# A change to a kernel

A Trainium2 kernel in raw Bass for eight cores. Each change is traced through the code before it is run; then its result is given, and at the end why.

## The inputs

From the reference program:

~~~python
kernel_name = 'mk_flamingo_gated_d4_seqx_r8_5a6b1c'
~~~

The reference program's inputs, by name, type and shape, before any split over the cores:

~~~text
x: float32 [8, 56, 256]
ctx_2048: float32 [8, 1500, 256]
mask_BxS2_ik0: int32 [8, 1500]
mask_BxS2_bf1: bool [8, 1500]
g_xattn: float32 [4]
g_ffn: float32 [4]
L0_xattn_Wq: float32 [256, 256]
L0_xattn_bq: float32 [256]
L0_xattn_Wk: float32 [256, 256]
L0_xattn_bk: float32 [256]
L0_xattn_Wv: float32 [256, 256]
L0_xattn_bv: float32 [256]
L0_xattn_Wo: float32 [256, 256]
L0_xattn_bo: float32 [256]
L0_xattn_ln_gamma: float32 [256]
L0_xattn_ln_beta: float32 [256]
L0_xattn_residual_scale: float32 []
L0_ffn_w_gate_router: float32 [8, 256]
L0_ffn_w_gate_proj: float32 [8, 96, 256]
L0_ffn_w_up_proj: float32 [8, 96, 256]
L0_ffn_w_down_proj: float32 [8, 256, 96]
L1_xattn_Wq: float32 [256, 256]
L1_xattn_Wk: float32 [256, 64]
L1_xattn_Wv: float32 [256, 64]
L1_xattn_Wo: float32 [256, 256]
L1_ffn_gate_w: float32 [32, 256]
L1_ffn_Wg: float32 [32, 96, 256]
L1_ffn_Wu: float32 [32, 96, 256]
L1_ffn_Wd: float32 [32, 256, 96]
L2_xattn_Wq: float32 [256, 256]
L2_xattn_Wg: float32 [256, 256]
L2_xattn_bg: float32 [256]
L2_xattn_Wkv: float32 [512, 256]
L2_xattn_Wo: float32 [256, 256]
L2_ffn_W_router: float32 [256, 8]
L2_ffn_We_gate: float32 [8, 256, 176]
L2_ffn_We_up: float32 [8, 256, 176]
L2_ffn_We_down: float32 [8, 176, 256]
L2_ffn_Ws_gate: float32 [256, 352]
L2_ffn_Ws_up: float32 [256, 352]
L2_ffn_Ws_down: float32 [352, 256]
L3_xattn_Wq: float32 [256, 256]
L3_xattn_bq: float32 [256]
L3_xattn_Wkv: float32 [256, 512]
L3_xattn_bkv: float32 [512]
L3_xattn_Wp: float32 [256, 256]
L3_xattn_bp: float32 [256]
L3_ffn_wa: float32 [256, 16]
L3_ffn_rg: float32 [16, 256, 128]
L3_ffn_rgb: float32 [16, 128]
L3_ffn_rw1: float32 [16, 256, 128]
L3_ffn_rb1: float32 [16, 128]
L3_ffn_rw2: float32 [16, 128, 256]
L3_ffn_rb2: float32 [16, 256]
L3_ffn_sg: float32 [2, 256, 128]
L3_ffn_sgb: float32 [2, 128]
L3_ffn_sw1: float32 [2, 256, 128]
L3_ffn_sb1: float32 [2, 128]
L3_ffn_sw2: float32 [2, 128, 256]
L3_ffn_sb2: float32 [2, 256]
~~~

## The kernel

This version passes the check below. Parts that the changes do not touch are left out, as marked.

~~~python
import math
import numpy as np
import concourse.bass as bass
from concourse import mybir
from contextlib import ExitStack
FP32 = mybir.dt.float32
BF16 = mybir.dt.bfloat16
# ... lines 8 to 13 stand in the diff
XY_AXES = mybir.AxisListType.XY
N_CORES = 8
B, S, D = 8, 56, 256
TP = 64
P2 = 2 * TP
T = 1500
KP, KN = 125, 12
KC = 500
H, HD = 16, 16
KT = D // 128
EPS_LN = 1e-5
ROUND = 12582912.0
BANK = 512
def wait(engine, semaphore, value):
    if value > 0:
        engine.wait_ge(semaphore, value)
# ... lines 30 to 34 left out
    def sb(self, name, shape, dt=FP32):
        return (self.region or self.kept).enter_context(self.nc.sbuf_tensor(name, shape, dt))
    def sem(self, name):
        return self.kept.enter_context(self.nc.semaphore(name))
    def link(self, instruction):
        self.dve_steps += 1
        instruction.then_inc(self.dve_step, 1)
        self.nc.vector.wait_ge(self.dve_step, self.dve_steps)
# ... lines 43 to 48 left out
        self.P, self.name, self.stack = P, name, ExitStack()
    def sb(self, name, shape, dt=FP32):
        return self.stack.enter_context(self.P.nc.sbuf_tensor(f"{self.name}_{name}", shape, dt))
    def free(self):
        self.stack.close()
class Setup:
    def __init__(self, P):
        self.P = P
        P.x, P.xn = P.sb("x", [P2, D]), P.sb("xn", [P2, D])
        P.xnT = P.sb("xnT", [128, KT, P2])
        P.norm_stats, P.norm_mean_var = P.sb("norm_stats", [P2, 6]), P.sb("norm_mean_var", [P2, 2])
        P.norm_var_eps, P.norm_sd, P.norm_rstd = P.sb("norm_var_eps", [P2, 1]), P.sb("norm_sd", [P2, 1]), P.sb("norm_rstd", [P2, 1])
        P.ident, P.pair_sum = P.sb("ident", [128, 128]), P.sb("pair_sum", [128, 128])
        P.ident16 = P.sb("ident16", [128, 128], BF16)
        P.consts = P.sb("consts", [128, 8 + 32 + 2 + 1])
        P.head_mask, P.iota, P.half_mask, P.row3 = P.consts[:, 0:8], P.consts[:, 8:40], P.consts[:, 40:42], P.consts[:, 42:43]
        P.table_trials = P.sb("table_trials", [1, 32])
        self.raw = P.sb("raw_gates", [128, 9])
        P.gates = P.sb("gates", [128, 9])
        P.x_loaded, P.consts_loaded = P.sem("x_loaded"), P.sem("consts_loaded")
        P.ident16_ready, P.gates_done = P.sem("ident16_ready"), P.sem("gates_done")
        P.ctx_loaded = P.sem("ctx_loaded")
        P.x_done, P.dve_step = P.sem("x_done"), P.sem("dve_step")
        P.norm_var, P.norm_std, P.norm_xn = P.sem("norm_var"), P.sem("norm_std"), P.sem("norm_xn")
        P.norm_turned, P.xnT_ready = P.sem("norm_turned"), P.sem("xnT_ready")
    def sync(self, sp):
        P = self.P
        sp.dma_start(P.ctxT[:], P.dram["own_ctxT"].rearrange("(c p) t -> p c t", p=128)).then_inc(P.ctx_loaded, 16)
        sp.dma_start(P.x[:], P.dram["x"]).then_inc(P.x_loaded, 16)
        sp.dma_start(P.ident[:], P.dram["ident"]).then_inc(P.consts_loaded, 16)
# ... lines 79 to 82 left out
        P = self.P
        act.wait_ge(P.consts_loaded, 4 * 16)
        P.nc.scalar.activation(P.gates[:, 0:8], self.raw[:, 0:8], ACT.Tanh).then_inc(P.gates_done, 1)
    def vector(self, dve):
        P, nc = self.P, self.P.nc
        dve.wait_ge(P.consts_loaded, 4 * 16)
        nc.vector.tensor_scalar(P.gates[:, 8:9], self.raw[:, 8:9], 0.0, 0.3, ALU.max, ALU.min)
        nc.vector.tensor_copy(P.ident16[:], P.ident[:]).then_inc(P.ident16_ready, 1)
        dve.wait_ge(P.gates_done, 1)
        dve.wait_ge(P.x_loaded, 16)
        nc.vector.tensor_scalar(P.x[:], P.x[:], 0.0, None, ALU.add).then_inc(P.x_done, 1)
        dve.wait_ge(P.x_done, 1)
class Norm:
    def __init__(self, P, stage):
        self.P, self.n = P, stage + 1
        self.turned = [P.ps[:, 7 - c, 0:P2] for c in range(KT)]
    def vector(self, dve):
        P, nc, n = self.P, self.P.nc, self.n
# ... lines 101 to 103 left out
        nc.vector.tensor_scalar(P.norm_var_eps[:], P.norm_mean_var[:, 1:2], EPS_LN, None, ALU.add).then_inc(P.norm_var, 1)
# ... lines 105 to 108 left out
        nc.vector.tensor_copy(P.xnT[:, 0, :], self.turned[0]).then_inc(P.xnT_ready, 1)
# ... lines 110 to 113 left out
        P, nc, n = self.P, self.P.nc, self.n
# ... lines 115 to 118 left out
    def copy(self, act):
        P, nc, n = self.P, self.P.nc, self.n
        act.wait_ge(P.norm_turned, n)
        nc.scalar.activation(P.xnT[:, 1, :], self.turned[1], ACT.Copy).then_inc(P.xnT_ready, 1)
    def tensor(self, pe):
        P, nc, n = self.P, self.P.nc, self.n
# ... lines 125 to 130 left out
class Weights:
# ... lines 132 to 134 left out
        self.P, self.early_pairs = P, early_pairs
        P.weights = self
        self.early = [self.slot(r) for r in range(self.SHARED)]
        self.late = list(self.early)
        P.w_loaded = [P.sem(f"w_loaded{r}") for r in range(self.EARLY_RING)]
        P.up_done, P.down_done = P.sem("up_done"), P.sem("down_done")
    def slot(self, r):
        sb = self.P.sb
# ... lines 143 to 147 left out
        self.keys, self.x3 = keys, x3
# ... lines 149 to 160 left out
    def sync(self, sp, ffn):
        P = self.P
        for i in range(ffn.n // 2):
# ... lines 164 to 166 left out
            if g >= self.early_pairs:
                through = max(self.early_pairs, g - self.LATE_RING + 1)
                if r == self.SHARED:
                    sp.wait_ge(self.keys.row_ready, 1)
                elif r == self.SHARED + 1:
                    sp.wait_ge(self.x3.score_done, self.x3.EARLY_FREE)
# ... lines 173 to 177 left out
class Ffn:
    UP_BANKS, LEAD = (0, 1, 7, 5), 2
    UP_RING = len(UP_BANKS)
    def __init__(self, P, k, first, E, n, F, routing, per, biased=False):
        self.P, self.k, self.first, self.E, self.n, self.F = P, k, first, E, n, F
# ... lines 183 to 185 left out
        sb = lambda name, shape, dt=FP32: P.sb(f"f{k}_{name}", shape, dt)
# ... lines 187 to 189 left out
        if k == 0:
            P.ffn_loaded = P.sem("ffn_loaded")
            P.router_done, P.logits_ready, P.exp_ready = P.sem("router_done"), P.sem("logits_ready"), P.sem("exp_ready")
            P.act_done, P.h_done, P.turn_done, P.hT_done = P.sem("act_done"), P.sem("h_done"), P.sem("turn_done"), P.sem("hT_done")
# ... lines 194 to 196 left out
            P.act_g, P.h, P.hT, P.acc = P.sb("act_g", [P2, 2, 128]), P.sb("h", [P2, 2, 128]), P.sb("hT", [128, 2, P2]), P.sb("acc", [P2, D])
# ... lines 198 to 201 left out
        self.act_g, self.h, self.hT, self.acc = P.act_g[:, :, 0:F], P.h[:, :, 0:F], P.hT[0:F], P.acc
# ... lines 203 to 207 left out
        self.turn_ps = [P.ps[0:F, 2 + b, 0:P2] for b in range(2)]
# ... lines 209 to 211 left out
        P, k = self.P, self.k
# ... lines 213 to 216 left out
    def tensor(self, pe):
        P, nc, F, k = self.P, self.P.nc, self.F, self.k
# ... lines 219 to 239 left out
        def turn(i):
# ... lines 241 to 243 left out
            nc.tensor.transpose(self.turn_ps[i % 2], self.h[:, i % 2, :], P.ident[:]).then_inc(P.turn_done, 1)
# ... lines 245 to 252 left out
        for i in range(self.n // 2 + self.LEAD + 1):
            if i < self.n // 2:
                up(i)
            if i == 1 and self.biased:
                pe.wait_ge(P.wT_wanted, 1)
                nc.tensor.transpose(self.wT_ps, self.w_blk[:], P.ident[:]).then_inc(P.wT_done, 1)
# ... lines 259 to 265 left out
        nc.tensor.matmul(self.comb_ps, P.pair_sum[:], self.acc[:], start=True, stop=True).then_inc(P.comb_done, 1)
    def scalar(self, act):
        P, nc, F, k = self.P, self.P.nc, self.F, self.k
# ... lines 269 to 271 left out
        if self.routing == "softmax_of_top":
            nc.scalar.activation(self.share[:, 1:2], self.share[:, 0:1], ACT.Exp).then_inc(P.exp_ready, 1)
        elif self.routing == "sigmoid":
            nc.scalar.activation(self.probs[:], self.logits[:], ACT.Sigmoid).then_inc(P.exp_ready, 1)
        else:
            nc.scalar.activation(self.probs[:], self.logits[:], ACT.Exp).then_inc(P.exp_ready, 1)
        P.load_table(gate_function)
        def gate(i):
# ... lines 280 to 282 left out
            nc.scalar.activation(self.act_g[:, i % 2, :], self.up_ps[i % self.UP_RING][:, 0:F], gate_function).then_inc(P.act_done, 1)
        def take(i):
            g = self.first + i
            act.wait_ge(P.turn_done, g + 1)
            wait(act, P.down_done, g - 1)
            nc.scalar.activation(self.hT[:, i % 2, :], self.turn_ps[i % 2], ACT.Copy).then_inc(P.hT_done, 1)
# ... lines 289 to 293 left out
    def vector(self, dve):
        P, nc, E, k, link = self.P, self.P.nc, self.E, self.k, self.P.link
        self.norm.vector(dve)
        self.route(dve)
        for i in range(self.n // 2):
            g = self.first + i
            dve.wait_ge(P.act_done, g + 1)
            wait(dve, P.turn_done, g - 1)
            nc.vector.scalar_tensor_tensor(self.h[:, i % 2, :], self.up_ps[i % self.UP_RING][:, self.F:2 * self.F], self.w_pair[:, i:i + 1],
                                           self.act_g[:, i % 2, :], ALU.mult, ALU.mult).then_inc(P.h_done, 1)
        dve.wait_ge(P.down_done, self.first + self.n // 2)
        nc.vector.tensor_copy(self.acc[:], self.acc_ps).then_inc(P.acc_ready, 1)
        dve.wait_ge(P.comb_done, k + 1)
        delta = self.comb_ps
        if self.biased:
            dve.wait_ge(P.acc_ready, k + 1)
            link(nc.vector.tensor_tensor(self.acc[:], self.comb_ps, P.xn[:], ALU.add))
            delta = self.acc[:]
        nc.vector.scalar_tensor_tensor(P.x[:], delta, P.gates[:, 4 + k:5 + k], P.x[:], ALU.mult, ALU.add).then_inc(P.x_done, 1)
    def route(self, dve):
        P, nc, E, k, link = self.P, self.P.nc, self.E, self.k, self.P.link
# ... lines 315 to 362 left out
        by_copy = self.w_blk[:].rearrange("p (i t) -> p i t", t=2)
# ... lines 364 to 369 left out
class Xattn0:
    HH, VW, NB, RING = 8, 32, 4, 3
    def __init__(self, P):
        self.P = P
        self.norm = Norm(P, 0)
        sb, sem = lambda name, *a: P.sb("x0_" + name, *a), lambda name: P.sem("x0_" + name)
# ... lines 376 to 384 left out
        self.score_done, self.clip_done, self.exp_done, self.pv_done = sem("score_done"), sem("clip_done"), sem("exp_done"), sem("pv_done")
        self.num_done, self.den_done, self.taken, self.o_done = sem("num_done"), sem("den_done"), sem("taken"), sem("o_done")
        self.var_ready, self.std_ready = sem("var_ready"), sem("std_ready")
        self.score_ps = [P.ps[:, 3 + 2 * p:5 + 2 * p, :] for p in range(2)]
        self.out_ps = P.ps[:, 7, :]
    N_LOADS = 10
    def allocate(self):
        P = self.P
# ... lines 393 to 398 left out
        self.num, self.den, self.rden, self.unit = (s.sb(n, [128, self.NB * S]) for n in ("num", "den", "rden", "unit"))
        self.oT = s.sb("oT", [128, self.NB, TP])
        self.delta = s.sb("delta", [P2, D])
# ... lines 402 to 415 left out
        last = u - self.RING
# ... lines 417 to 420 left out
    def tensor(self, pe, next_layer):
        P, nc = self.P, self.P.nc
# ... lines 423 to 443 left out
        def scores(n):
# ... lines 445 to 448 left out
            last.then_inc(self.score_done, 1)
        def weigh(n):
            pe.wait_ge(self.exp_done, n + 1)
            for head in range(H):
                g, k = head % self.NB, head // self.NB
                last = nc.tensor.matmul(self.out_ps[self.VW * g:self.VW * (g + 1), k * S:(k + 1) * S], self.v[:, n, head, :],
                                        self.probs[n % 2][:, head // self.HH, head % self.HH, :], start=(n == 0), stop=(n == KN - 1),
                                        skip_group_check=True)
            last.then_inc(self.pv_done, 1)
# ... lines 458 to 477 left out
        P, nc = self.P, self.P.nc
# ... lines 479 to 483 left out
    def gpsimd(self, pool):
        P, nc = self.P, self.P.nc
        nc.gpsimd.memset(self.v[:, :, :, HD:self.VW], 0.0).then_inc(self.v_fill, 1)
        pool.wait_ge(self.v_fill, 1)
        nc.gpsimd.memset(self.v[:, :, :, HD:HD + 1], 1.0).then_inc(self.v_fill, 1)
# ... lines 489 to 494 left out
    def scalar(self, act, next_layer):
        P, nc = self.P, self.P.nc
# ... lines 497 to 505 left out
        for h in range(2):
            act.wait_ge(self.q_done, h + 1)
            nc.scalar.activation(self.qT[:, h, :], self.score_ps[h][:, 0, 0:S], ACT.Identity, bias=self.bq[:, h:h + 1]).then_inc(self.q_ready, 1)
        act.wait_ge(self.scale_ready, 1)
        for n in range(KN):
            act.wait_ge(self.clip_done, n + 1)
            wait(act, self.pv_done, n - 1)
            nc.scalar.activation(self.probs[n % 2][:], self.clipped[n % 2][:], ACT.Exp, bias=self.ebias[:, n:n + 1],
                                 scale=self.escale[:, n:n + 1]).then_inc(self.exp_done, 1)
# ... lines 515 to 519 left out
    def vector(self, dve, keys):
        P, nc, link = self.P, self.P.nc, self.P.link
# ... lines 522 to 528 left out
        nc.vector.tensor_scalar(self.ebias[:], self.keep[:], -1.0, 50.0, ALU.add, ALU.mult).then_inc(self.scale_ready, 1)
# ... lines 530 to 535 left out
        for n in range(KN):
            dve.wait_ge(self.score_done, n + 1)
            wait(dve, self.exp_done, n - 1)
            nc.vector.tensor_scalar(self.clipped[n % 2][:].rearrange("p h a q -> p h (a q)"), self.score_ps[n % 2][0:KP, :, 0:self.HH * S], -200.0, 200.0,
                                    ALU.max, ALU.min).then_inc(self.clip_done, 1)
        dve.wait_ge(self.pv_done, KN)
        nc.vector.tensor_copy(self.num[:], self.out_ps[:, 0:self.NB * S]).then_inc(self.num_done, 1)
# ... lines 543 to 549 left out
        nc.vector.tensor_tensor(self.oT[:, :, 0:S], self.num[:].rearrange("p (k q) -> p k q", q=S),
                                self.unit[:].rearrange("p (k q) -> p k q", q=S), ALU.mult).then_inc(self.taken, 1)
        delta = self.delta
# ... lines 553 to 557 left out
        nc.vector.tensor_scalar(self.var_eps[:], self.mean_var[:, 1:2], EPS_LN, None, ALU.add).then_inc(self.var_ready, 1)
# ... lines 559 to 563 left out
        nc.vector.scalar_tensor_tensor(P.x[:], delta[:], P.gates[:, 0:1], P.x[:], ALU.mult, ALU.add).then_inc(P.x_done, 1)
class Xattn1:
    G, HG, GD, VW, MASKED = 4, 4, 64, 32, -2.0 ** 100
    PAIRS = 8
    N_LOADS = 7
    def __init__(self, P):
        self.P = P
        self.norm = Norm(P, 2)
        sb, sem = lambda name, *a: P.sb("x1_" + name, *a), lambda name: P.sem("x1_" + name)
# ... lines 573 to 579 left out
        self.score_done, self.max_done, self.exp_done, self.probs_ready = sem("score_done"), sem("max_done"), sem("exp_done"), sem("probs_ready")
        self.turn_done, self.turned, self.pv_done, self.out_taken, self.o_done = (
            sem("turn_done"), sem("turned"), sem("pv_done"), sem("out_taken"), sem("o_done"))
        self.score_ps = [P.ps[:, 3 * p:3 * p + 3, :] for p in range(2)]
        self.turn_ps = P.ps[0:KP, 6, :].rearrange("p (n t) -> p n t", t=P2)
        self.out_ps = P.ps[:, 7, :]
# ... lines 586 to 588 left out
        P = self.P
# ... lines 590 to 592 left out
        self.negmax, self.den, self.rden = (s.sb(n, [P2, self.PAIRS]) for n in ("negmax", "den", "rden"))
        self.oT = s.sb("oT", [128, self.HG, TP])
# ... lines 595 to 608 left out
        P, nc = self.P, self.P.nc
# ... lines 610 to 615 left out
        P, nc = self.P, self.P.nc
# ... lines 617 to 622 left out
    def tensor(self, pe):
        P, nc = self.P, self.P.nc
# ... lines 625 to 629 left out
        def scores(t):
            wait(pe, self.exp_done, t - 1)
# ... lines 632 to 634 left out
            last.then_inc(self.score_done, 1)
        def weigh(t):
            g = t // 2
            pe.wait_ge(self.probs_ready, t + 1)
            for third in range(3):
                u = 3 * t + third
                wait(pe, self.turned, u)
# ... lines 642 to 644 left out
                last.then_inc(self.turn_done, 1)
# ... lines 646 to 650 left out
        def values(t, g, third):
            u = 3 * t + third
            pe.wait_ge(self.turned, u + 1)
# ... lines 654 to 656 left out
            last.then_inc(self.pv_done, 1)
# ... lines 658 to 665 left out
        pe.wait_ge(self.out_taken, 1)
# ... lines 667 to 670 left out
    def gpsimd(self, pool):
        nc = self.P.nc
        for rows in (self.kx, self.qx):
            nc.gpsimd.memset(rows[64:], 0.0).then_inc(self.rows_cleared, 1)
        pool.wait_ge(self.rows_cleared, 2)
        nc.gpsimd.memset(self.v[:, :, :, HD:], 0.0).then_inc(self.v_fill, 1)
    def take_projections(self, act):
        P, nc = self.P, self.P.nc
        for c3 in range(3):
            act.wait_ge(self.proj_done, c3 + 1)
            nc.scalar.activation(self.kx[0:self.GD, c3 * KC:(c3 + 1) * KC], P.ps[0:self.GD, 1 + c3, 0:KC], ACT.Copy)
            nc.scalar.activation(self.vT[self.GD:, c3 * KC:(c3 + 1) * KC], P.ps[self.GD:, 1 + c3, 0:KC], ACT.Copy).then_inc(self.proj_taken, 1)
    def take_values(self, act):
        P, nc = self.P, self.P.nc
        for half in range(2):
            act.wait_ge(self.vT_done, half + 1)
            nc.scalar.activation(self.v[:, half * 6:(half + 1) * 6, :, 0:HD], P.ps[0:KP, 4 + half, 0:6 * self.GD].rearrange("p (n g d) -> p n g d", g=self.G, d=HD),
                                 ACT.Copy).then_inc(self.v_taken, 1)
    def scalar(self, act):
        P, nc = self.P, self.P.nc
        self.norm.scalar(act, ACT.Exp)
        def exponential(t):
            act.wait_ge(self.max_done, t + 1)
            wait(act, self.turn_done, 3 * (t - 1))
            nc.scalar.activation(self.probs[t % 2][:].rearrange("p (c n) -> p c n", c=3), self.score_ps[t % 2][:, :, 0:KC], ACT.Exp,
                                 bias=self.negmax[:, t:t + 1], accum_out=self.den[:, t:t + 1]).then_inc(self.exp_done, 1)
        def copy_turned(t, third):
            u = 3 * t + third
            act.wait_ge(self.turn_done, u + 1)
            wait(act, self.pv_done, u - 1)
            nc.scalar.activation(self.pT[u % 2][:], self.turn_ps, ACT.Copy).then_inc(self.turned, 1)
# ... lines 702 to 707 left out
    def vector(self, dve):
        P, nc, link = self.P, self.P.nc, self.P.link
        self.norm.vector(dve)
        dve.wait_ge(self.loaded, 16 * self.N_LOADS)
        nc.vector.tensor_scalar(self.kx[64:65, :], self.keep[64:65, :], -self.MASKED, self.MASKED, ALU.mult, ALU.add).then_inc(self.mask_ready, 1)
        dve.wait_ge(self.q_done, 1)
        for a in range(self.HG):
            nc.vector.tensor_tensor(self.qx[0:64].rearrange("r (g b) a q -> r g b a q", b=2)[:, :, a // 2, a % 2, :],
                                    P.ps[0:self.GD, 5, a * TP:(a + 1) * TP].unsqueeze(1).broadcast_to([64, self.G, TP]),
                                    self.group_mask[:].unsqueeze(2).broadcast_to([64, self.G, TP]), ALU.mult).then_inc(self.q_taken, 1)
        def largest(t):
            dve.wait_ge(self.score_done, t + 1)
            nc.vector.tensor_reduce(self.negmax[:, t:t + 1], self.score_ps[t % 2][:, :, 0:KC], XY_AXES, ALU.max, negate=True).then_inc(self.max_done, 1)
        def divided(t):
            dve.wait_ge(self.exp_done, t + 1)
            link(nc.vector.reciprocal(self.rden[:, t:t + 1], self.den[:, t:t + 1]))
            nc.vector.tensor_scalar(self.probs[t % 2][:], self.probs[t % 2][:], self.rden[:, t:t + 1], None, ALU.mult).then_inc(self.probs_ready, 1)
        def copy_turned(t, third):
            u = 3 * t + third
            dve.wait_ge(self.turn_done, u + 1)
            wait(dve, self.pv_done, u - 1)
            nc.vector.tensor_copy(self.pT[u % 2][:], self.turn_ps).then_inc(self.turned, 1)
# ... lines 730 to 737 left out
        dve.wait_ge(self.pv_done, 3 * self.PAIRS)
        nc.vector.tensor_copy(self.oT[:].rearrange("p a q -> p (a q)"), self.out_ps[:, 0:self.HG * TP]).then_inc(self.out_taken, 1)
        dve.wait_ge(self.o_done, 1)
        nc.vector.scalar_tensor_tensor(P.x[:], P.ps[:, 0, 0:D], P.gates[:, 1:2], P.x[:], ALU.mult, ALU.add).then_inc(P.x_done, 1)
class Xattn2:
    RING = 3
    N_LOADS = 6
    def __init__(self, P):
        self.P = P
        self.norm = Norm(P, 4)
        sb, sem = lambda name, *a: P.sb("x2_" + name, *a), lambda name: P.sem("x2_" + name)
# ... lines 749 to 752 left out
        self.kv_done, self.low_done, self.relu_done, self.exp_done = (sem(n) for n in ("kv_done", "low_done", "relu_done", "exp_done"))
# ... lines 754 to 758 left out
        self.out_ps = P.ps[:, 5, 0:4 * TP].rearrange("p (h w t) -> p h w t", h=2, w=2)
    def allocate(self):
        P = self.P
        s = Scratch(P, "x2")
        self.fq, self.lq, self.eq, self.gateT, self.oT = (s.sb(n, [128, 2, TP]) for n in ("fq", "lq", "eq", "gateT", "oT"))
# ... lines 764 to 766 left out
        self.rden = s.sb("rden", [128, 2, TP])
# ... lines 768 to 775 left out
        P, nc = self.P, self.P.nc
# ... lines 777 to 816 left out
    def scalar(self, act):
        P, nc = self.P, self.P.nc
# ... lines 819 to 821 left out
        nc.scalar.activation(self.eq[:], self.lq[:], ACT.Exp).then_inc(self.q_exp, 1)
        for n in range(KN):
# ... lines 824 to 828 left out
            nc.scalar.activation(self.ek[r][:], self.low[r][:], ACT.Exp).then_inc(self.exp_done, 1)
# ... lines 830 to 834 left out
    def vector(self, dve):
        P, nc, link = self.P, self.P.nc, self.P.link
# ... lines 837 to 843 left out
        nc.vector.tensor_tensor(self.fq[:], self.fq[:], self.eq[:], ALU.add).then_inc(self.fq_ready, 1)
        def features(n):
            r = n % self.RING
            dve.wait_ge(self.relu_done, n + 1)
            dve.wait_ge(self.exp_done, n + 1)
            wait(dve, self.sum_done, n - 2)
            nc.vector.tensor_tensor(self.fk[r][:], self.pos[r][:], self.ek[r][:], ALU.add).then_inc(self.fk_done, 1)
        for n in range(KN):
# ... lines 852 to 855 left out
            wait(dve, self.exp_done, n - 2)
# ... lines 857 to 872 left out
        nc.vector.tensor_tensor(self.oT[:], self.rden[:], self.gateT[:], ALU.mult).then_inc(self.out_read, 1)
        dve.wait_ge(self.o_done, 1)
        nc.vector.scalar_tensor_tensor(P.x[:], P.ps[:, 0, 0:D], P.gates[:, 2:3], P.x[:], ALU.mult, ALU.add).then_inc(P.x_done, 1)
class Queries3:
    PAIRS = H // 2
    ROWS = 3 * 2 * HD
    N_LOADS = 3
    def __init__(self, P):
        self.P = P
        self.norm = Norm(P, 6)
        sb, sem = lambda name, *a: P.sb("q3_" + name, *a), lambda name: P.sem("q3_" + name)
        self.wq, self.bq, self.pair_mask = sb("wq", [128, KT, D]), sb("bq", [128, D]), sb("pair_mask", [self.ROWS, P2])
        self.loaded = sem("loaded")
        self.q_done, self.parts_done, self.turned, self.qS_ready = sem("q_done"), sem("parts_done"), sem("turned"), sem("qS_ready")
        self.q_ps, self.turn_ps = P.ps[:, 3, 0:D], P.ps[0:self.ROWS, 5, :].bitcast(BF16)
    def allocate(self):
        P = self.P
        sb = lambda name, *a: P.sb("q3_" + name, *a)
# ... lines 891 to 900 left out
        P, nc = self.P, self.P.nc
# ... lines 902 to 906 left out
    def turn(self, pe):
        P, nc = self.P, self.P.nc
        pe.wait_ge(self.parts_done, 1)
        pe.wait_ge(P.ident16_ready, 1)
        turned = self.turn_ps.rearrange("p (n t) -> p n t", t=TP)
# ... lines 912 to 914 left out
        last.then_inc(self.turned, 1)
    def scalar(self, act):
        self.norm.scalar(act, ACT.Exp)
    def vector(self, dve):
        P, nc, link = self.P, self.P.nc, self.P.link
# ... lines 920 to 936 left out
        dve.wait_ge(self.turned, 1)
        nc.vector.tensor_tensor(self.qS[:], self.turn_ps.rearrange("p (n t) -> p n t", t=P2),
                                self.pair_mask[:].unsqueeze(1).broadcast_to([self.ROWS, self.PAIRS, P2]), ALU.mult).then_inc(self.qS_ready, 1)
class Keys3:
    TILES = 6
# ... lines 942 to 947 left out
    def __init__(self, P, queries):
        self.P, self.queries = P, queries
        sb, sem = lambda name, *a: P.sb("k3_" + name, *a), lambda name: P.sem("k3_" + name)
        self.wkv, self.bkv = sb("wkv", [128, KT, 2 * D]), sb("bkv", [128, 2 * D])
        self.v_scale = sb("v_scale", [128, 2])
        self.b_rows, self.one_rows = sb("b_rows", [128, D], BF16), sb("one_rows", [128, KP], BF16)
        self.row = sb("row", [KP, D])
# ... lines 955 to 959 left out
        self.turn_done, self.part0_done, self.rest_done = sem("turn_done"), sem("part0_done"), sem("rest_done")
# ... lines 961 to 963 left out
        self.turn_ps = [P.ps[:, 3 + 2 * h:5 + 2 * h, 0:self.WIDTH] for h in range(2)]
# ... lines 965 to 969 left out
        P = self.P
# ... lines 971 to 973 left out
        self.steps = [s.sb(f"steps{r}", [KP, self.TILES, D]) for r in range(2)]
# ... lines 975 to 985 left out
    def sync(self, sp, first_keys):
        def load(s):
            r = s % self.CTX_RING
            wait(sp, self.kv_done, self.TILES * (s - self.CTX_RING + 1))
# ... lines 990 to 1007 left out
    def tensor(self, pe):
        P, nc = self.P, self.P.nc
        def turn(s):
            pe.wait_ge(self.khat_done, s + 1)
            for h in range(2):
# ... lines 1013 to 1017 left out
                last.then_inc(self.turn_done, 1)
# ... lines 1019 to 1021 left out
        for s in range(self.SLABS):
            pe.wait_ge(self.ctx_in[s % self.CTX_RING], 16 * (s // self.CTX_RING + 1))
            for j in range(self.TILES):
# ... lines 1025 to 1027 left out
                for c in range(KT):
                    nc.tensor.matmul(bank, self.ctx[s % self.CTX_RING][:, c, j * KP:(j + 1) * KP], self.wkv[:, c, :], start=(c == 0), stop=False,
                                     skip_group_check=True)
                nc.tensor.matmul(bank[:, D:2 * D], self.one_rows[:], self.b_rows[:], start=False, stop=True, skip_group_check=True).then_inc(self.kv_done, 1)
# ... lines 1032 to 1045 left out
    def scalar(self, act):
        P, nc = self.P, self.P.nc
        def first_part(s, h):
            act.wait_ge(self.turn_done, 2 * s + h + 1)
            wait(act, self.stored[0], 16 * s)
            nc.scalar.activation(self.part[0][:, h], self.turn_ps[h], ACT.Copy).then_inc(self.part0_done, 1)
        def second_part(s, h):
            act.wait_ge(self.rest_done, 2 * s + h + 1)
            wait(act, self.stored[1], 16 * s)
            nc.scalar.activation(self.part[1][:, h], self.rest[h][:], ACT.Copy).then_inc(self.part1_done, 1)
        for s in range(self.SLABS):
            for j in range(self.TILES):
# ... lines 1058 to 1062 left out
                nc.scalar.activation(self.v32[:, t, :], self.kv_ps[t % self.RING][:, D:2 * D], ACT.Copy).then_inc(self.kv_taken, 1)
# ... lines 1064 to 1072 left out
    def heads(self, t):
        return t.rearrange("p n (h e) -> p (n h) e", e=HD)
    def wide(self, t):
        return t[:].unsqueeze(2).broadcast_to([KP, self.TILES * H, HD])
    def gpsimd(self, pool):
        P, nc = self.P, self.P.nc
# ... lines 1079 to 1083 left out
        for s in range(self.SLABS):
            pool.wait_ge(self.steps_done, s + 1)
            steps = self.heads(self.steps[s % 2][:])
            nc.gpsimd.tensor_tensor(steps, steps, self.wide(self.scale[s % 2]), ALU.mult).then_inc(self.khat_done, 1)
# ... lines 1088 to 1091 left out
    def vector_bias(self, dve):
        P, nc, link = self.P, self.P.nc, self.P.link
        dve.wait_ge(self.loaded, 32)
        rest, part, rows = P.acc[:], P.h[:].bitcast(BF16).rearrange("p a n -> p (a n)")[:, 0:D], self.b_rows[:]
        link(nc.vector.tensor_copy(self.one_rows[:], P.row3.broadcast_to([128, KP])))
        link(nc.vector.tensor_copy(rest, self.bkv[:, D:2 * D]))
        for x in range(3):
            link(nc.vector.tensor_copy(part, rest))
            if x == 0:
                link(nc.vector.tensor_scalar(rows, part, P.ident[:, x:x + 1], None, ALU.mult))
            else:
                link(nc.vector.scalar_tensor_tensor(rows, part, P.ident[:, x:x + 1], rows, ALU.mult, ALU.add))
# ... lines 1104 to 1106 left out
    def vector(self, dve):
        P, nc, link = self.P, self.P.nc, self.P.link
        nc.vector.memset(self.ones[:], 1.0)
        link(nc.vector.memset(self.vmax[:], 0.0))
        def rest(s):
            for h in range(2):
                dve.wait_ge(self.part0_done, 2 * s + h + 1)
                wait(dve, self.part2_done, 2 * (s - 1) + h + 1)
                nc.vector.tensor_tensor(self.rest[h][:], self.turn_ps[h], self.part[0][:, h], ALU.subtract).then_inc(self.rest_done, 1)
        for s in range(self.SLABS):
            r = s % 2
            dve.wait_ge(self.kv_taken, self.TILES * (s + 1))
            k, steps = self.k[r], self.steps[r]
            wait(dve, self.khat_done, s - 1)
            link(nc.vector.tensor_tensor(k[:], k[:], self.bkv[0:KP, 0:D].unsqueeze(1).broadcast_to([KP, self.TILES, D]), ALU.add))
# ... lines 1122 to 1124 left out
            wait(dve, self.turn_done, 2 * (s - 1))
            link(nc.vector.tensor_tensor(self.heads(steps[:]), self.heads(k[:]), self.wide(self.inv[r]), ALU.mult))
            nc.vector.tensor_scalar(steps[:], steps[:], ROUND, -ROUND, ALU.add, ALU.add).then_inc(self.steps_done, 1)
            if s + 1 >= self.LAG:
                rest(s + 1 - self.LAG)
            link(nc.vector.tensor_reduce(self.row[:], self.v32[:, s * self.TILES:(s + 1) * self.TILES, :].rearrange("p n d -> p d n"), X_AXIS, ALU.max,
                                         apply_absolute_value=True))
            link(nc.vector.tensor_tensor(self.vmax[:], self.vmax[:], self.row[:], ALU.max))
        nc.vector.tensor_copy(self.row[:, 0:1], self.vmax[:, 0:1]).then_inc(self.vmax_turned, 1)
# ... lines 1134 to 1136 left out
        link(nc.vector.tensor_reduce(self.v_scale[:], self.vscale_ps[:, 0:2 * KP].rearrange("p (h t) -> p h t", h=2), X_AXIS, ALU.max))
        link(nc.vector.tensor_scalar(self.v_scale[:], self.v_scale[:], 1.0 / 127.0, 1e-8, ALU.mult, ALU.max))
        link(nc.vector.reciprocal(self.vinv[:], self.v_scale[:]))
        for h in range(2):
            last = nc.vector.tensor_scalar(self.vdiag[:, h, :], P.ident[:], self.vinv[:, h:h + 1], None, ALU.mult)
        last.then_inc(self.diag_done, 1)
        dve.wait_ge(self.row_done, 1)
        nc.vector.tensor_copy(self.row[:], self.vscale_ps[0:KP, 256:256 + D]).then_inc(self.row_ready, 1)
class Xattn3:
    PAIRS = H // 2
    CHUNK = 1000
    NC = B * T // CHUNK
    TILES = CHUNK // KP
    AHEAD = NC + 2
    V_AHEAD = 3
    K_SLOTS, SLOT = 9, 2
    FIRST_SLOTS = 4
    EARLY_FREE = PAIRS * NC - NC + SLOT
    ROWS = 3 * 2 * HD
    def __init__(self, P, queries, keys):
        self.P, self.queries, self.keys = P, queries, keys
        sb, sem = lambda name, *a: P.sb("x3_" + name, *a), lambda name: P.sem("x3_" + name)
        self.wp, self.bp = sb("wp", [128, KT, D]), sb("bp", [128, D])
        self.loaded = sem("loaded")
# ... lines 1161 to 1173 stand in the diff
        width = self.SLOT * self.CHUNK
        keys_ring = s.sb("kS", [128, self.K_SLOTS * width], BF16)
        self.kS = [keys_ring[0:self.ROWS, r * width:(r + 1) * width] for r in range(self.K_SLOTS)]
        last_first = (self.PAIRS - 1) * self.NC // self.SLOT % self.K_SLOTS
        free = self.K_SLOTS - self.NC // self.SLOT
# ... lines 1179 to 1192 stand in the diff
        sp.dma_start(self.wp[:], dram["x3_wp"].rearrange("(c p) n -> p c n", p=128)).then_inc(self.loaded, 16)
        sp.dma_start(self.bp[:], dram["x3_bp"]).then_inc(self.loaded, 16)
    N_LOADS = 2
    def first_bank(self, g, k):
        return self.P.ps[:, 2 * (g % 2 if g < self.NC else 0) + k, 0:KC]
    def sync(self, sp):
        for x in range(3):
            sp.wait_ge(self.keys.stored[x], 16 * self.keys.SLABS)
        sp.wait_ge(self.keys.row_ready, 1)
        for u in range(self.FIRST_SLOTS, self.PAIRS * self.NC // self.SLOT):
            wait(sp, self.score_done, self.SLOT * (u - self.K_SLOTS + 1))
            self.load(sp, u)
    def load(self, sp, u):
        r = u % self.K_SLOTS
        p, c = divmod(u * self.SLOT, self.NC)
        for x in range(3):
            sp.dma_start(self.kS[r][x * 2 * HD:(x + 1) * 2 * HD, :],
                         self.keys.kT_dram[x, p * 2 * HD:(p + 1) * 2 * HD, c * self.CHUNK:(c + self.SLOT) * self.CHUNK]).then_inc(self.k_loaded[r], 16)
    def sync_first(self, sp):
        sp.wait_ge(self.keys.kv_done, B * KN)
        sp.wait_ge(self.keys.steps_done, self.keys.SLABS)
        needed = -(-self.FIRST_SLOTS * self.SLOT * self.CHUNK // self.keys.ROWS)
        for x in range(3):
            sp.wait_ge(self.keys.stored[x], 16 * needed)
        for u in range(self.FIRST_SLOTS):
            self.load(sp, u)
    def tensor(self, pe):
        P, nc = self.P, self.P.nc
        pe.wait_ge(self.loaded, 16 * self.N_LOADS)
        pe.wait_ge(self.queries.qS_ready, 1)
        pe.wait_ge(self.keys.row_ready, 1)
        def scores(bank, g, k):
            slot, at = self.kS[g // self.SLOT % self.K_SLOTS], g % self.SLOT * self.CHUNK + k * KC
            return nc.tensor.matmul(bank, self.queries.qS[:, g // self.NC, :], slot[:, at:at + KC], start=True, stop=True)
        def first(g, k):
            u = g // self.SLOT
            if g % self.SLOT == 0 and k == 0:
                pe.wait_ge(self.k_loaded[u % self.K_SLOTS], 48 * (u // self.K_SLOTS + 1))
            wait(pe, self.max_done, 2 * g + k - (3 if g <= self.NC else 1))
            scores(self.first_bank(g, k), g, k).then_inc(self.first_done, 1)
        def second(g):
            wait(pe, self.exp_done, g - 1)
            if g == 0:
                pe.wait_ge(self.max_done, 2 * self.NC)
            for k in range(2):
# ... lines 1238 to 1256 stand in the diff
            for k in range(2):
                first(g, k)
            if g >= self.AHEAD - 2:
                second(g - self.AHEAD + 2)
        for g in range(chunks):
            turn(g)
            if g + self.AHEAD < chunks:
                first(g + self.AHEAD, 0)
            if g + 2 < chunks:
                second(g + 2)
            if g >= 1:
                weigh(g - 1)
            if g + self.AHEAD < chunks:
# ... lines 1270 to 1283 stand in the diff
            for t in range(2):
                last = nc.tensor.matmul(P.ps[t * TP:(t + 1) * TP, 2, 0:D], self.oT[:, h, :], self.wp[:, h, :], start=(h == 0), stop=(h == 1))
        last.then_inc(self.o_done, 1)
    def scalar(self, act):
        P, nc = self.P, self.P.nc
        def exponential(g):
            p, c = divmod(g, self.NC)
# ... lines 1291 to 1307 stand in the diff
        for g in range(self.PAIRS * self.NC):
            p, c = divmod(g, self.NC)
            wait(pool, self.v8_done, g - 1)
            nc.gpsimd.tensor_tensor(self.v_steps[g % 2][:], self.keys.v32[:, c * self.TILES:(c + 1) * self.TILES, p * 2 * HD:(p + 1) * 2 * HD],
                                    self.keys.row[:, p * 2 * HD:(p + 1) * 2 * HD].unsqueeze(1).broadcast_to([KP, self.TILES, 2 * HD]), ALU.mult)\
                .then_inc(self.v_scaled, 1)
    def vector(self, dve):
        P, nc, link = self.P, self.P.nc, self.P.link
        def first(g):
            p, c = divmod(g, self.NC)
            for k in range(2):
                dve.wait_ge(self.first_done, 2 * g + k + 1)
                nc.vector.tensor_reduce(self.largest[:, p % 2, 2 * c + k:2 * c + k + 1], self.first_bank(g, k), X_AXIS, ALU.max).then_inc(self.max_done, 1)
            if c == self.NC - 1:
                dve.wait_ge(self.max_done, 2 * g + 2)
                link(nc.vector.tensor_reduce(self.m[:], self.largest[:, p % 2, :], X_AXIS, ALU.max, negate=True))
# ... lines 1324 to 1333 stand in the diff
            nc.vector.tensor_scalar(self.v8[:, c * self.TILES:(c + 1) * self.TILES, p, :], self.v_steps[g % 2][:], ROUND, -ROUND, ALU.add, ALU.add)\
                .then_inc(self.v8_done, 1)
        chunks = self.PAIRS * self.NC
        dve.wait_ge(self.keys.row_ready, 1)
        for g in range(self.AHEAD):
# ... lines 1339 to 1348 stand in the diff
                first(g + self.AHEAD)
        link(nc.vector.tensor_reduce(self.den[:], self.sums[:], X_AXIS, ALU.add))
        link(nc.vector.reciprocal(self.den[:], self.den[:]))
# ... lines 1352 to 1369 stand in the diff
def build_program(nc, dram, out):
    P = Program(nc, dram, out)
    with P.kept:
        P.ps = P.kept.enter_context(nc.psum_tensor("banks", [128, 8, BANK], FP32))
        setup = Setup(P)
        f0 = Ffn(P, 0, 0, 8, 8, 96, "softmax_of_top", 1)
        f1 = Ffn(P, 1, 4, 32, 32, 96, "top8", 1)
        f2 = Ffn(P, 2, 20, 8, 20, 88, "softmax", 2)
        f3 = Ffn(P, 3, 30, 16, 18, 128, "sigmoid", 1, biased=True)
        weights = Weights(P, f3.first)
        queries = Queries3(P)
        keys = Keys3(P, queries)
        x3 = Xattn3(P, queries, keys)
        with ExitStack() as P.region:
            P.ctxT = P.sb("ctxT", [128, KT, T])
            x0, x1, x2 = Xattn0(P), Xattn1(P), Xattn2(P)
            weights.allocate_early()
            x1.allocate_values()
            for stage in (x0, x1, x2):
                stage.allocate()
# ... lines 1390 to 1395 stand in the diff
        P.region = None
        stored = P.sem("stored")
        with nc.Block() as block:
            @block.sync
            def _(sp):
                setup.sync(sp)
                x0.early_loads(sp)
                f0.early_loads(sp)
                keys.early_loads(sp)
                for stage in (x1, f1, x2, f2, queries, x3, f3):
                    stage.early_loads(sp)
                for f in (f0, f1, f2):
                    weights.sync(sp, f)
                keys.sync(sp, x3.sync_first)
                x3.sync(sp)
                weights.sync(sp, f3)
                sp.wait_ge(P.x_done, 9)
                sp.dma_start(out, P.x[0:S, :]).then_inc(stored, 16)
                sp.wait_ge(stored, 16)
            @block.tensor
            def _(pe):
# ... lines 1417 to 1423 left out
                keys.tensor(pe)
                x3.tensor(pe)
                f3.tensor(pe)
            @block.scalar
            def _(act):
# ... lines 1429 to 1436 left out
                keys.scalar(act)
                x3.scalar(act)
                f3.scalar(act)
            @block.vector
            def _(dve):
                setup.vector(dve)
                x0.vector(dve, keys)
# ... lines 1444 to 1449 left out
                keys.vector(dve)
                x3.vector(dve)
                f3.vector(dve)
            @block.gpsimd
            def _(pool):
                x1.gpsimd(pool)
                x0.gpsimd(pool)
                keys.gpsimd(pool)
                x3.gpsimd(pool)
def laid_out(i, core):
# ... lines 1460 to 1462 left out
    def rows(a, n=128):
        return np.broadcast_to(a.reshape(1, -1), (n, a.size))
# ... lines 1465 to 1468 left out
    tile = np.zeros((TP, D), np.float32)
    tile[0:S] = i["x"][core]
# ... lines 1471 to 1474 left out
    d["ident"] = np.eye(128, dtype=np.float32)
    d["pair_sum"] = (p[:, None] % TP == p[None] % TP).astype(np.float32)
    head_mask = (p[:, None] // HD == np.arange(8)[None]).astype(np.float32)
    iota = np.broadcast_to(np.arange(32, dtype=np.float32), (128, 32))
    half_mask = (p[:, None] // TP == np.arange(2)[None]).astype(np.float32)
    d["consts"] = np.concatenate([head_mask, iota, half_mask, (p[:, None] < 3).astype(np.float32)], 1)
    d["raw_gates"] = np.concatenate([rows(i["g_xattn"]), rows(i["g_ffn"]), rows(i["L0_xattn_residual_scale"])], 1)
# ... lines 1482 to 1484 left out
    wo[:, 0:HD] = i["L0_xattn_Wo"].T.reshape(4, 4, HD, D).transpose(1, 2, 0, 3)
    d["x0_wo"] = wo.reshape(128, 4, D)
    d["den_pick"] = (p[:, None] == p[None] // 32 * 32 + HD).astype(np.float32)
    d["x0_bq"], d["x0_bk"] = halves(i["L0_xattn_bq"]), halves(i["L0_xattn_bk"])
    for n, s in (("bv", "bv"), ("bo", "bo"), ("gamma", "ln_gamma"), ("beta", "ln_beta")):
        d[f"x0_{n}"] = rows(i[f"L0_xattn_{s}"])
# ... lines 1491 to 1553 left out
~~~

## The check

Each version is built for the chip and then run in the instruction-level simulator with its race detector on. The run must end, and the outputs must be finite and agree with the reference within bounds. A version can fail by a data race, a semaphore race, a deadlock, NaN or inf, wrong values, a read of memory that it has not written, or a refusal by the build. The simulator fills memory that was never written with NaN and refuses most reads of bytes that still belong to an earlier tile.

## Change 1, to the kernel above

~~~diff
--- before.py
+++ after.py
@@ -8,6 +8,7 @@
 U32 = mybir.dt.uint32
 I32 = mybir.dt.int32
 U8 = mybir.dt.uint8
+U16 = mybir.dt.uint16
 ALU = mybir.AluOpType
 ACT = mybir.ActivationFunctionType
 X_AXIS = mybir.AxisListType.X
@@ -1161,13 +1162,17 @@
         self.v_scaled, self.v8_done = sem("v_scaled"), sem("v8_done")
         self.k_loaded = [sem(f"k_loaded{r}") for r in range(self.K_SLOTS)]
         self.first_done, self.max_done, self.bias_ready = sem("first_done"), sem("max_done"), sem("bias_ready")
-        self.score_done, self.exp_done, self.r8_done = sem("score_done"), sem("exp_done"), sem("r8_done")
+        self.score_done, self.exp_done = sem("score_done"), sem("exp_done")
         self.turn_done, self.copied, self.pv_done = sem("turn_done"), sem("copied"), sem("pv_done")
         self.out_taken, self.out_turned, self.o_ready, self.o_turned, self.oT_ready, self.o_done = (
             sem(n) for n in ("out_taken", "out_turned", "o_ready", "o_turned", "oT_ready", "o_done"))
         self.score_ps = [P.ps[:, 2 + 2 * r:4 + 2 * r, 0:KC] for r in range(2)]
         self.turn_ps = P.ps[0:KP, 6, :].bitcast(BF16).rearrange("p (n t) -> p n t", t=P2)
-        self.out_ps = P.ps[:, 7, 0:2 * 2 * S].rearrange("p (h t) -> p h t", h=2)
+        self.turned_steps = P.ps[0:KP, 6, :].bitcast(U16).rearrange("p (n a t) -> p n a t", a=2, t=TP)
+        self.out_ps = P.ps[:, 7, 0:4 * 2 * S].rearrange("p (b t) -> p b t", b=4)
+    def allocate_maxima(self):
+        sb = lambda name, *a: self.P.sb("x3_" + name, *a)
+        self.largest, self.bias, self.m = sb("largest", [P2, 2, 2 * self.NC]), sb("bias", [P2, 2]), sb("m", [P2, 1])
     def allocate(self):
         P, keys = self.P, self.keys
         s = Scratch(P, "x3")
@@ -1179,14 +1184,13 @@
         self.early_free = keys_ring[:, (last_first - free) * width:(last_first + 1) * width].bitcast(FP32)
         self.v8 = keys.values[0:KP].bitcast(BF16).rearrange("p (n h x d) -> p n h x d", h=self.PAIRS, x=2, d=2 * HD)[:, :, :, 0, :]
         self.v_steps = [s.sb(f"v_steps{r}", [KP, self.TILES, 2 * HD]) for r in range(2)]
-        self.e, self.r8 = ([s.sb(f"{n}{r}", [P2, self.CHUNK], dt) for r in range(2)] for n, dt in (("e", FP32), ("r8", BF16)))
+        self.steps = [s.sb(f"steps{r}", [P2, self.CHUNK], U16) for r in range(2)]
         self.r8T = [s.sb(f"r8T{r}", [KP, self.TILES, 2, S], BF16) for r in range(2)]
-        self.largest, self.bias = s.sb("largest", [P2, 2, 2 * self.NC]), s.sb("bias", [P2, 2])
-        self.m = s.sb("m", [P2, 1])
+        self.out, self.o = s.sb("out", [P2, 4, 128]), s.sb("o", [P2, 2, D])
         self.sums, self.den = s.sb("sums", [P2, self.PAIRS, self.NC]), s.sb("den", [P2, self.PAIRS])
         self.rden = s.sb("rden", [P2, self.PAIRS, 2])
         self.o_half, self.oT = s.sb("o_half", [128, 2, TP]), s.sb("oT", [128, 2, TP])
-        self.out, self.o, self.delta = P.h, P.act_g, P.acc
+        self.delta = P.acc
         s.free()
     def early_loads(self, sp):
         dram = self.P.dram
@@ -1238,19 +1242,20 @@
                 last = scores(self.score_ps[g % 2][:, k, :], g, k)
             last.then_inc(self.score_done, 1)
         def turn(g):
-            pe.wait_ge(self.r8_done, g + 1)
+            pe.wait_ge(self.exp_done, g + 1)
             wait(pe, self.copied, g)
+            bits = self.steps[g % 2][:].bitcast(BF16)
             for i in range(self.TILES):
-                last = nc.tensor.transpose(self.turn_ps[:, i, :], self.r8[g % 2][:, i * KP:(i + 1) * KP], P.ident16[:])
+                last = nc.tensor.transpose(self.turn_ps[:, i, :], bits[:, i * KP:(i + 1) * KP], P.ident16[:])
             last.then_inc(self.turn_done, 1)
         def weigh(g):
             p, c = divmod(g, self.NC)
             pe.wait_ge(self.v8_done, g + 1)
             pe.wait_ge(self.copied, g + 1)
-            rows = slice(p % 4 * 2 * HD, (p % 4 + 1) * 2 * HD)
             for i in range(self.TILES):
-                last = nc.tensor.matmul(self.out_ps[rows, p // 4], self.v8[:, c * self.TILES + i, p, :], self.r8T[g % 2][:, i].rearrange("p a t -> p (a t)"),
-                                        start=(c == 0 and i == 0), stop=(c == self.NC - 1 and i == self.TILES - 1), skip_group_check=True)
+                row = (p % 2 * 2 + i % 2) * 2 * HD
+                last = nc.tensor.matmul(self.out_ps[row:row + 2 * HD, p // 2], self.v8[:, c * self.TILES + i, p, :], self.r8T[g % 2][:, i].rearrange("p a t -> p (a t)"),
+                                        start=(c == 0 and i < 2), stop=(c == self.NC - 1 and i >= self.TILES - 2), skip_group_check=True)
             last.then_inc(self.pv_done, 1)
         chunks = self.PAIRS * self.NC
         for g in range(self.AHEAD):
@@ -1270,14 +1275,15 @@
                 first(g + self.AHEAD, 1)
         weigh(chunks - 1)
         pe.wait_ge(self.out_taken, 1)
-        turned = P.ps[:, 0, 0:2 * 128].rearrange("p (h d) -> p h d", h=2)
-        for h in range(2):
-            last = nc.tensor.transpose(turned[:, h, :], self.out[:, h, :], P.ident[:])
+        turned = P.ps[:, 0, 0:4 * 128].rearrange("p (b d) -> p b d", b=4)
+        for b in range(4):
+            last = nc.tensor.transpose(turned[:, b, :], self.out[:, b, :], P.ident[:])
         last.then_inc(self.out_turned, 1)
         pe.wait_ge(self.o_ready, 1)
         back = P.ps[:, 1, 0:2 * 128].rearrange("p (h t) -> p h t", h=2)
         for h in range(2):
-            last = nc.tensor.transpose(back[:, h, :], self.o[:, h, :], P.ident[:])
+            for j in range(2):
+                last = nc.tensor.matmul(back[:, h, :], self.o[:, j, h * 128:(h + 1) * 128], P.ident[:], start=(j == 0), stop=(j == 1))
         last.then_inc(self.o_turned, 1)
         pe.wait_ge(self.oT_ready, 1)
         for h in range(2):
@@ -1291,17 +1297,18 @@
             if c == 0:
                 act.wait_ge(self.bias_ready, p + 1)
             act.wait_ge(self.score_done, g + 1)
-            wait(act, self.r8_done, g - 1)
-            nc.scalar.activation(self.e[g % 2][:].rearrange("p (k n) -> p k n", k=2), self.score_ps[g % 2], ACT.Exp, bias=self.bias[:, p % 2:p % 2 + 1],
+            wait(act, self.turn_done, g - 1)
+            nc.scalar.activation(self.steps[g % 2][:].rearrange("p (k n) -> p k n", k=2), self.score_ps[g % 2], ACT.Exp, bias=self.bias[:, p % 2:p % 2 + 1],
                                  scale=self.queries.pair_scale[:, p:p + 1], accum_out=self.sums[:, p, c:c + 1]).then_inc(self.exp_done, 1)
         chunks = self.PAIRS * self.NC
         exponential(0)
         for g in range(chunks):
             if g + 1 < chunks:
                 exponential(g + 1)
-            act.wait_ge(self.turn_done, g + 1)
-            wait(act, self.pv_done, g - 1)
-            nc.scalar.activation(self.r8T[g % 2][:], self.turn_ps.rearrange("p n (a t) -> p n a t", a=2)[:, :, :, 0:S], ACT.Copy).then_inc(self.copied, 1)
+            if g % 2 == 0:
+                act.wait_ge(self.turn_done, g + 1)
+                wait(act, self.pv_done, g - 1)
+                nc.scalar.activation(self.r8T[g % 2][:], self.turned_steps[:, :, :, 0:S], ACT.Copy).then_inc(self.copied, 1)
     def gpsimd(self, pool):
         P, nc = self.P, self.P.nc
         pool.wait_ge(self.keys.row_ready, 1)
@@ -1324,10 +1331,10 @@
                 link(nc.vector.tensor_tensor(self.m[:], self.m[:], self.queries.pair_scale[:, p:p + 1], ALU.mult))
                 wait(dve, self.exp_done, self.NC * (p - 1))
                 nc.vector.tensor_scalar(self.bias[:, p % 2:p % 2 + 1], self.m[:], math.log(255.0), None, ALU.add).then_inc(self.bias_ready, 1)
-        def rounded(g):
-            dve.wait_ge(self.exp_done, g + 1)
-            wait(dve, self.turn_done, g - 1)
-            nc.vector.tensor_scalar(self.r8[g % 2][:], self.e[g % 2][:], ROUND, -ROUND, ALU.add, ALU.add).then_inc(self.r8_done, 1)
+        def copied(g):
+            dve.wait_ge(self.turn_done, g + 1)
+            wait(dve, self.pv_done, g - 1)
+            nc.vector.tensor_copy(self.r8T[g % 2][:], self.turned_steps[:, :, :, 0:S]).then_inc(self.copied, 1)
         def rounded_values(g):
             p, c = divmod(g, self.NC)
             dve.wait_ge(self.v_scaled, g + 1)
@@ -1339,10 +1346,9 @@
             first(g)
             if self.AHEAD - 2 - self.V_AHEAD <= g < self.AHEAD - 2:
                 rounded_values(g - self.AHEAD + 2 + self.V_AHEAD)
-        rounded(0)
         for g in range(chunks):
-            if g + 1 < chunks:
-                rounded(g + 1)
+            if g % 2 == 1:
+                copied(g)
             if g + self.V_AHEAD < chunks:
                 rounded_values(g + self.V_AHEAD)
             if g + self.AHEAD < chunks:
@@ -1352,18 +1358,22 @@
         for t in range(2):
             link(nc.vector.tensor_scalar(self.rden[:, :, t], self.den[:], P.half_mask[:, t:t + 1], None, ALU.mult))
         dve.wait_ge(self.pv_done, chunks)
-        by_copy = self.out[:].rearrange("p h (a t) -> p h a t", a=2)
+        by_copy = self.out[:].rearrange("p b (a t) -> p b a t", a=2)
         nc.vector.memset(by_copy[:, :, :, S:], 0.0)
-        for h in range(2):
-            last = nc.vector.tensor_scalar(by_copy[:, h, :, 0:S], self.out_ps[:, h].rearrange("p (a t) -> p a t", a=2), self.keys.v_scale[:, h:h + 1], None, ALU.mult)
-        last.then_inc(self.out_taken, 1)
+        nc.vector.tensor_copy(by_copy[:, :, :, 0:S], self.out_ps.rearrange("p b (a t) -> p b a t", a=2)).then_inc(self.out_taken, 1)
         dve.wait_ge(self.out_turned, 1)
-        nc.vector.tensor_tensor(self.o[:].rearrange("p h (n e) -> p (h n) e", e=HD), P.ps[:, 0, 0:2 * 128].rearrange("p (n e) -> p n e", e=HD),
-                                self.rden[:].rearrange("p n t -> p (n t)").unsqueeze(2).broadcast_to([P2, H, HD]), ALU.mult).then_inc(self.o_ready, 1)
+        turned = P.ps[:, 0, 0:4 * 128].rearrange("p (n j t e) -> p n j t e", j=2, t=2, e=HD)
+        for j in range(2):
+            last = nc.vector.tensor_tensor(self.o[:, j].rearrange("p (n t e) -> p n t e", t=2, e=HD), turned[:, :, j],
+                                           self.rden[:].unsqueeze(3).broadcast_to([P2, self.PAIRS, 2, HD]), ALU.mult)
+        last.then_inc(self.o_ready, 1)
         dve.wait_ge(self.o_turned, 1)
         back = P.ps[:, 1, 0:2 * 128].rearrange("p (h t) -> p h t", h=2)
-        link(nc.vector.tensor_copy(self.o_half[:], back[:, :, 0:TP]))
-        nc.vector.tensor_tensor(self.oT[:], self.o_half[:], back[:, :, TP:], ALU.add).then_inc(self.oT_ready, 1)
+        for h in range(2):
+            link(nc.vector.tensor_scalar(self.o_half[:, h], back[:, h, 0:TP], self.keys.v_scale[:, h:h + 1], None, ALU.mult))
+        for h in range(2):
+            last = nc.vector.scalar_tensor_tensor(self.oT[:, h], back[:, h, TP:], self.keys.v_scale[:, h:h + 1], self.o_half[:, h], ALU.mult, ALU.add)
+        last.then_inc(self.oT_ready, 1)
         dve.wait_ge(self.o_done, 1)
         link(nc.vector.tensor_tensor(self.delta[:], P.ps[:, 2, 0:D], self.bp[:], ALU.add))
         nc.vector.scalar_tensor_tensor(P.x[:], self.delta[:], P.gates[:, 3:4], P.x[:], ALU.mult, ALU.add).then_inc(P.x_done, 1)
@@ -1390,6 +1400,7 @@
         with ExitStack() as P.region:
             keys.allocate_values()
             queries.allocate()
+            x3.allocate_maxima()
             keys.allocate()
             x3.allocate()
             weights.allocate_late(keys, x3)
~~~

### Trace

1. The diff, in its order.
 - `U16` is added as a dtype name.
 - Xattn3 setup: semaphore `r8_done` goes. `turned_steps` is a uint16 view of bank 6. `out_ps` becomes bank 7, four blocks of 112 columns.
 - `allocate_maxima` takes `largest`, `bias`, `m` out of the scratch. It is called before `keys.allocate()`.
 - Scratch: `e`, `r8` are replaced by uint16 `steps`. `out` [128,4,128] and `o` [128,2,256] become own tiles.
 - PE: `turn` waits on `exp_done`; `weigh` splits tiles by `i % 2`; four output transposes; `back` becomes pairs of matmuls.
 - ACT: Exp writes `steps`; it copies turned tiles for even g only.
 - DVE: `rounded` becomes `copied` for odd g; the tail applies `v_scale` after `back`.

2. Bank sizes. `out_ps` takes 4 * 2 * 56 = 448 fp32 columns, within 512. `turned` takes 4 * 128 = 512, exactly bank 0. `turned_steps` is 8 * 2 * 64 = 1024 uint16 = 2048 bytes, exactly bank 6. Each matmul output stays in one bank.

3. The scratch. Old `e` plus `r8` is 2*4000 + 2*2000 = 12000 bytes per partition. New `steps`, `out`, `o` are 4000 + 2048 + 2048 = 8096. The x3 side shrinks. The maxima add 192 + 8 + 4 bytes below both scratches. The total cannot be formed from the printed lines, and the growth is small.

4. Can a shifted x3 tile be written while a Keys3 tile below it is still in use? `keys_ring` is the first x3 tile, so its place relative to the keys scratch keeps its order. `largest` is written at `first(0)`, which needs only `row_ready` and the early slots, while the store DMAs may still be reading `part`. It now has memory of its own, under both scratches, so that overlap cannot arise.
 `steps` is written first by `exponential(0)`, behind `bias_ready` 1, behind `first(11)`, which needs slot 11 // 2 = 5. Slot 5 is loaded by `sync`, not by `sync_first` (`FIRST_SLOTS` = 4), hence after `sp.wait_ge(self.keys.stored[x], 16 * self.keys.SLABS)` for all x. The stores are over. `sums` comes with the same instruction; `r8T`, `out`, `o` come later. `v_steps` keeps its offset after the ring.

5. `steps` reuse. `exponential(g)` has `wait(act, self.turn_done, g - 1)`. At g = 2 it needs 1, so `turn(0)` has read `steps[0]`. At g = 95 it needs 94, so `turn(93)` is done, the last reader of slot 1. `turn(g)` waits `exp_done` g + 1, the write itself.

6. `r8T` and `copied`, now incremented by two engines. Can a wait be met by the wrong increment? `turn(g)` waits `copied` >= g, and copy g waits `turn_done` >= g + 1. ACT's copy 0 gives 1, then `turn(1)`, then DVE's copy 1 gives 2, then `turn(2)`, and so on to 96. The increments form one chain, so each value has one producer. The slot guard `pv_done` >= g - 1 means `weigh(g - 2)` has finished. `weigh(g)` waits `copied` g + 1. Bank 6 is never read by both engines at once, and PE rewrites it only after the copy.

7. Deadlock. DVE at odd g now waits for `turn(g)` before `first(g + 14)`. `turn(g)` needs `exp(g)`, whose bias for pair p needs `first(12p + 11)`, done in DVE iteration 12p - 3, before any g of pair p. For g = 13, p = 1: iteration 9.
 PE iteration g issues turn(g), first(g+14,0), second(g+2), weigh(g-1), first(g+14,1). `first(g+14, 0)` needs `max_done` 2(g+14) - 1, given by DVE iteration g - 1, whose waits on PE are for PE iteration g - 1 and older. `weigh(g-1)` needs `v8_done` g, made in DVE iteration g - 4, and copy g - 1, which needs `weigh(g-3)`. ACT's `exponential(g+1)` needs `second(g+1)`, issued in PE iteration g - 1. No cycle appears.
 At the end g = 95 is odd, so DVE waits `turn_done` 96, behind `exp_done` 96. The reduce of `sums` is still ordered after the last accumulator write, though its old wait went with `rounded`.

8. The uint16 path. Exp with bias log 255 gives at most about 255, so the uint16 patterns are 0 to 255. Viewed as bf16 these are zero, subnormals and the smallest normals, never NaN or inf. The Trainium skill's PSUM page says that a transpose writes the input dtype uncast, and that 2-byte elements go as pairs into words. Here each run is 128 elements at a 256-byte offset, unit step and even, so each element lands at its own address. Input and output are both bf16. Reading PSUM as a 2-byte dtype is allowed on ACT and DVE, and conversion of 0..255 to bf16 is exact.
 Does ACT round to nearest when it writes uint16? The Trainium skill does not say, and the old code rounded explicitly with `ROUND`. Nor is it stated that a subnormal survives the simulator's transpose. Both stay as residual risks. `accum_out` goes to fp32 `sums` as before; the skill has the accumulator adding fp32 results, so the narrower output does not alter it.

9. `weigh` in bank 7. p = 0 uses rows 0 (i even) and 32 (i odd), block 0; p = 1 uses rows 64 and 96, block 0; p = 7 uses 64 and 96, block 3. `start=(c == 0 and i < 2)` sets the clear once per quadrant. Does the start of p = 2 in quadrants 0 and 1 spoil p = 0? It clears bits of the whole bank over those quadrants, but not data, and p = 0 has closed. Within a group, i = 2 finds its bits set by i = 0 and adds. `stop` falls at i = 6 and 7. All 128 rows by 448 columns get written.

10. The layout after transposing. The flat column in `turned` is b*128 + (p%2)*64 + j*32 + t*16 + e. With n = 2b + p%2 this is `(n j t e)`, n = 8, total 512. `o[:, j]` is `(n t e)`, head 2n + t, 256 wide. `rden[:]` [128,8,2] broadcast over e gives [128,8,2,16], equal to both others. There are three free dimensions, which match a 3-D pattern, and t,e are contiguous. Only one input is in PSUM. The half mask removes the wrong head in each row half, as before.

11. `back`: `o[:, j, h*128:(h+1)*128]` transposed times identity, summed over j = 0, 1, yields both tile halves. h = 0 closes before h = 1 starts in the same bank, so the second clear harms nothing. Output partitions are h*128 + partition = head*16 + e, the same feature index that `v_scale[:, h]` scaled in the old `out_ps`. Moving the scale past the linear steps keeps the value. `o_half` is linked per h before `scalar_tensor_tensor` reads it.

12. `out`: the memset covers columns 56..63 of each copy, the copy covers 0..55, so PE reads written bytes only. Bank 0 was last used by `first`; DVE finished those reductions before `out_taken`, which PE awaits. Bank 2 is reused for the projection after all Exp reads, as step 7 shows.

13. Weighing. No printed line leads to a fault in ordering, memory or shape. The riskiest new access is the early write of `largest`, closed by `x3.allocate_maxima()` standing before `keys.allocate()`. What remains is rounding on the uint16 write, subnormals in the transpose, and unseen space. A pass is the forecast, with wrong values as the main alternative.

Verdict before the run: it passes the check (chance of passing: 82 in 100).

### Result

The version passed the check. It also gave the right result on a Trainium2 chip.

## Why change 1 passed

A near version failed with a data race:

~~~text
RaceCondition: Single-core race (core 0)
READ(k3_part0) without proper synchronization with prior op WRITE(x3_largest) which is DVE instruction #457, but this READ is only synchronized with DVE instructions through #445. The current op is SDMA packets on HWDGE queue of SP (qSPDynamicHW) engines 0,1,2,3,4,5,6,7,8,9,10,11,12,13,14,15 (#178 on engine 0).
Prior Instruction I-7671 : DVE TensorReduce wait:S[x3_first_done]>=1 out=[dt.float32@x3_largest_set:[[48, 128], [1, 1]]] in=[dt.float32@banks_set:[[4096, 128], [1, 500]]] op=AluOpType.max axis=AxisListType.X  update:S[x3_max_done]++1
[cut]
~~~

From that version to this one:

~~~diff
--- before.py
+++ after.py
@@ -1171,4 +1171,7 @@
         self.turned_steps = P.ps[0:KP, 6, :].bitcast(U16).rearrange("p (n a t) -> p n a t", a=2, t=TP)
         self.out_ps = P.ps[:, 7, 0:4 * 2 * S].rearrange("p (b t) -> p b t", b=4)
+    def allocate_maxima(self):
+        sb = lambda name, *a: self.P.sb("x3_" + name, *a)
+        self.largest, self.bias, self.m = sb("largest", [P2, 2, 2 * self.NC]), sb("bias", [P2, 2]), sb("m", [P2, 1])
     def allocate(self):
         P, keys = self.P, self.keys
@@ -1184,10 +1187,9 @@
         self.steps = [s.sb(f"steps{r}", [P2, self.CHUNK], U16) for r in range(2)]
         self.r8T = [s.sb(f"r8T{r}", [KP, self.TILES, 2, S], BF16) for r in range(2)]
-        self.largest, self.bias = s.sb("largest", [P2, 2, 2 * self.NC]), s.sb("bias", [P2, 2])
-        self.m = s.sb("m", [P2, 1])
+        self.out, self.o = s.sb("out", [P2, 4, 128]), s.sb("o", [P2, 2, D])
         self.sums, self.den = s.sb("sums", [P2, self.PAIRS, self.NC]), s.sb("den", [P2, self.PAIRS])
         self.rden = s.sb("rden", [P2, self.PAIRS, 2])
         self.o_half, self.oT = s.sb("o_half", [128, 2, TP]), s.sb("oT", [128, 2, TP])
-        self.out, self.o, self.delta = s.sb("out", [P2, 4, 128]), s.sb("o", [P2, 2, D]), P.acc
+        self.delta = P.acc
         s.free()
     def early_loads(self, sp):
@@ -1399,4 +1401,5 @@
             keys.allocate_values()
             queries.allocate()
+            x3.allocate_maxima()
             keys.allocate()
             x3.allocate()
~~~

The fragile place is the first write of `largest`. `first(0)` runs behind `row_ready` and `first_done`, and PE needs only slots loaded by `sync_first`, which waits for a part of each `stored[x]`. The full wait, `16 * self.keys.SLABS`, stands in `sync` and guards later slots. So stores from `k3_part0` may still be reading when DVE writes the first maximum.

In the near version `largest` was an x3 scratch tile. This change replaced 12000 bytes of `e` and `r8` by 4000 bytes of `steps`, which put `largest` 8000 bytes lower. The message names the pair: a READ of `k3_part0` by SP's DMA against the WRITE of `x3_largest`, DVE #457, with the read synchronized only through #445. That the old, higher address protected the earlier kernel is likely, as the Keys3 layout is left out.

`x3.allocate_maxima()` before `keys.allocate()` gives the three maxima tiles memory that neither scratch covers. `steps` and `sums` stay in scratch safely: their first write needs `first(11)`, slot 5, hence the full store waits. The rule comes from the code and the message: tiles that share bytes need an order between the old reader and the new writer.

The trace in hindsight. The forecast was right. Step 4 decided it: it names the stores still reading `part`, and clears `steps` through 11 // 2 = 5, past `FIRST_SLOTS` = 4; step 13 rightly calls `largest` the riskiest access. It does not say that `largest` would have moved 8000 bytes down. Step 3 left the space total open because of left-out lines; the build settles it. Step 8 left open the rounding of the uint16 write and subnormals in the transpose; the pass shows only that neither took the simulator's outputs out of bounds, not which way the write rounds, and the separate chip run gave the right result.

To carry over. When a scratch tile shrinks in a region that overlays another stage's scratch, recompute where each later tile lands, and check that its first writer waits for every DMA still reading the old bytes. Tiles written before the full store wait must not lie on bytes that the stores still read.
